# A change to a kernel

A Trainium2 kernel in raw Bass. Each change is traced through the code before it is run; then its result is given, and at the end why.

## The inputs

From the reference program:

~~~python
kernel_name = 'mk_early_fusion_d2_tok_img256_r4_3bea68'
~~~

The reference program's inputs, by name, type and shape:

~~~text
x: float32 [8, 3, 128, 128]
txt: float32 [8, 128, 64]
L0_tok_Wp: float32 [768, 64]
L0_tok_bp: float32 [64]
L0_tok_W1: float32 [2, 64]
L0_tok_b1: float32 [64]
L0_tok_W2: float32 [64, 64]
L0_tok_b2: float32 [64]
L0_attn_W_alpha: float32 [64, 64]
L0_attn_W_beta: float32 [64, 64]
L0_attn_W_unary: float32 [64, 64]
L0_attn_b_unary: float32 [64]
L0_attn_W_r: float32 [64, 64]
L0_ffn_ln1_w: float32 [64]
L0_ffn_ln2_w: float32 [64]
L0_ffn_wq: float32 [64, 64]
L0_ffn_wk: float32 [32, 64]
L0_ffn_wv: float32 [32, 64]
L0_ffn_wo: float32 [64, 64]
L0_ffn_router_w: float32 [8, 64]
L0_ffn_w1: float32 [8, 170, 64]
L0_ffn_w2: float32 [8, 64, 170]
L0_ffn_w3: float32 [8, 170, 64]
L1_attn_Wt: float32 [64, 32]
L1_attn_Wx: float32 [32, 64]
L1_attn_bh: float32 [32]
L1_attn_Wa: float32 [32, 1]
L1_attn_ba: float32 [1]
L1_ffn_Wr: float32 [64, 8]
L1_ffn_br: float32 [8]
L1_ffn_W1: float32 [8, 64, 128]
L1_ffn_b1: float32 [8, 128]
L1_ffn_W2: float32 [8, 128, 64]
L1_ffn_b2: float32 [8, 64]
L1_ffn_gamma: float32 [64]
L1_ffn_beta: float32 [64]
~~~

## The kernel

This version passes the check below. Parts that the changes do not touch are left out, as marked.

~~~python
from contextlib import ExitStack
import numpy as np
import concourse.bass as bass
from concourse import mybir
ALU = mybir.AluOpType
ACT = mybir.ActivationFunctionType
F32 = mybir.dt.float32
BF16 = mybir.dt.bfloat16
X = mybir.AxisListType.X
B = 8
CH, HW, PS = 3, 128, 16
NPS = HW // PS
NPATCH = NPS * NPS
TXT = 128
N = NPATCH + TXT
D = 64
P = N // 2
NT = 2 * B
TOK = B * N
KC = CH * PS * PS // 128
PAIRS = B // 2
CW = 2 * N
NH, NKV, HD = 4, 2, 16
NE, HID = 8, 170
HALL = NE * HID
MT = -(-HALL // 128)
MPAD = MT * 128
U = 32
IB = 128 // U
NCH = P // IB
RND = 8
FE = 128
CAP = float(-(-TOK * 5 // (4 * 8)))
NEG = -1e30
EARLY = 6
QK = (5, 0)
FILLS = 13
RSQ = {}
_at = 0
for _name, _n in (("z1", PAIRS), ("z2", PAIRS), ("xn", PAIRS), ("xr", 1), ("z3", PAIRS), ("z4", PAIRS), ("y", PAIRS)):
    RSQ[_name] = _at
    _at += _n
# ... lines 43 to 59 left out
def early_fusion(nc, patches, wpatch, txt, w64_d, wrrow, tok66, tok3, c128_d, b2_d, idb_d, sel_d, rep_d, mask_d, hot_d, out):
    qrows = nc.dram_tensor("qrows", (2, B, 3, P, U), BF16, kind="Internal").ap()
    with ExitStack() as ctx:
        def sb(name, shape, dt=F32):
            return ctx.enter_context(nc.sbuf_tensor(name, shape, dt))
        S = {n: ctx.enter_context(nc.semaphore(n)) for n in (
# ... lines 66 to 71 left out
            "xn", "rr", "z2", "xT_mm", "xT", "v_mm", "vall", "qk_mm", "rope_cs", "keys", "headq", "vb", "s_mm", "nmax", "p_exp", "pnorm",
            "pt_mm", "pt_sb0", "pt_sb1", "y_mm", "y_sb0", "y_sb1", "pr_mm", "x2",
            "xr", "rT_mm", "rT", "x_parts", "lg_mm", "lg_max", "lg_exp", "wp3", "wT_mm", "wT", "up0_mm", "up_mm", "silu", "bw", "hh",
            "dn_mm", "ym", "ymT_mm", "h2",
            "z3", "aT_mm", "aT", "q_mm", "k_mm", "qp", "kb", "kp", "bld_mm", "tanh", "al_mm", "al_sb", "amax", "aexp", "pn",
            "pt2_mm", "pt2", "c_mm", "h3",
            "z4", "fT_mm", "fT", "z_parts", "msum", "rl_mm", "rl_max", "rl_exp", "ld_mm", "r2max", "r2exp", "e2exp",
            "wd", "zb", "hb", "wdT_mm", "wdT", "b2w_mm", "dg", "wB_mm", "bB_mm", "wbc", "w2s", "e1_mm", "gelu", "e2_mm", "oT",
            "o_mm", "y_out")}
        w64 = sb("w64", [128, NW64])
        c128 = sb("c128", [128, NC128])
        xP = sb("xP", [128, KC, B * NPATCH])
        wpT = sb("wpT", [128, KC, D])
# ... lines 85 to 91 left out
        GT = sb("GT", [D, D])
        GC = sb("GC", [128, 2 * D])
        def w(name, lo=0, hi=None):
            at, n = W64[name]
            return w64[:, at + lo:at + (n if hi is None else hi)]
        def c(name):
            at, n = C128[name]
            return c128[:, at:at + n]
        ident = c("ident")
        H = sb("H", [P, NT, D])
        Z = sb("Z", [P, NT, D])
        Y = sb("Y", [P, NT, D])
        XH = sb("XH", [P, 2, NT, D])
        XN, HZ = XH[:, 0], XH[:, 1]
        XR = XH[:, :, :, :].rearrange("p a t d -> p (a t d)").rearrange("p (t a d) -> p t a d", a=2, d=D)
        V = XN
# ... lines 108 to 113 left out
        TA = sb("TA", [128, TOK])
        TB = sb("TB", [128, TOK])
        embS = sb("embS", [D, B * NPATCH])
        ZV = sb("ZV", [D, B * D])
        PB = sb("PB", [128, B, D])
# ... lines 119 to 121 left out
        SP_ = sb("SP_", [128, 2, 2, NH, 3 * P])
# ... lines 123 to 126 left out
        PT = SP_[0:P, 1]
# ... lines 128 to 139 left out
        QA = up_sb[:, :, :, :].rearrange("p a b n -> p (a b n)")[:, 0:TOK]
        kcs = up_sb[:, 2, :, :]
        NUP = 2 * HALL + NE * FE
        WUP = w64[:, W64["w1"][0]:W64["w1"][0] + NUP]
# ... lines 144 to 146 left out
        X11, X22, X31 = x3[:, 0, :], x3[:, 1, :], x3[:, 2, :]
# ... lines 148 to 151 left out
        RH = sb("RH", [3 * U + 6, B, 2, N], BF16)
        LQ_ = sb("LQ_", [128, B, NCH, 128], BF16)
        LQ = LQ_[0:3 * U + 6]
        TH = SP_[:, :, :, :, :].rearrange("p a b c d -> p (a b c d)")[:, 0:12 * CW].rearrange("p (s j n) -> p s j n", s=4, j=3)
        AL = headq[:, 0, :].rearrange("p (a n) -> p a n", a=2)
        ast = sb("ast", [128, 2, 4])
        PT2 = headq[0:P, 1, :].rearrange("p (a n) -> p a n", a=2)
        ms = sb("ms", [128, B])
        rt = sb("rt", [B, 16, NE])
        rs = sb("rs", [B, 24])
# ... lines 162 to 171 left out
        ps = ctx.enter_context(nc.psum_tensor("ps", [128, 8, 512], F32))
        def bank(i, rows, *dims):
            n = 1
            for x in dims:
                n *= x
            v = ps[0:rows, i, 0:n]
            if len(dims) == 2:
                v = v.rearrange("p (a b) -> p a b", a=dims[0])
            if len(dims) == 3:
                v = v.rearrange("p (a b c) -> p a b c", a=dims[0], b=dims[1])
            return v
        def mm(out_, lhsT, rhs, start=True, stop=True, **k):
            return nc.tensor.matmul(out_, lhsT, rhs, start=start, stop=stop, **k)
        def bc(ap, n):
            return ap.unsqueeze(2).to_broadcast([ap.shape[0], ap.shape[1], n])
        def after(eng, name, n):
            if not isinstance(n, int) or n > 0:
                eng.wait_ge(S[name], n)
# ... lines 190 to 215 left out
        def _(pool):
# ... lines 217 to 231 left out
            def rsqrt(n, out_, in_, eps):
                pool.wait_ge(S["var"], n)
                nc.gpsimd.tensor_scalar(out_, in_, eps, None, ALU.add).then_inc(S["veps"], 1)
                pool.wait_ge(S["veps"], n)
                half = mhalf[:, 0:out_.shape[1]]
                nc.gpsimd.tensor_tensor(out_, out_, half, ALU.pow).then_inc(S["rstd"], 1)
            def layer_rstd(name, c):
                rsqrt(RSQ[name] + c + 1, rstd[:, 4 * c:4 * c + 4], mv[:, 4 * c:4 * c + 4, 1], 1e-5)
            for g in range(PAIRS):
                layer_rstd("z1", g)
            pool.wait_ge(S["z1"], PAIRS)
            nc.gpsimd.tensor_tensor(HZ[:, :, :], H[:, :, :], Z[:, :, :], ALU.add).then_inc(S["hz1"], 1)
            for g in range(PAIRS):
                layer_rstd("z2", g)
# ... lines 246 to 248 left out
            pool.wait_ge(S["w_lead"], 2)
            nc.gpsimd.tensor_tensor(WUP[D:128], WUP[D:128], W12[D:128, :], ALU.subtract).then_inc(S["w_rest"], 1)
            pool.wait_ge(S["w_rest"], 1)
            for g in range(PAIRS):
# ... lines 253 to 255 left out
            def head_queries(g):
                after(pool, "s_mm", g * 2)
                nc.gpsimd.tensor_tensor(headq[:, :, :], QA[:, bass.ds(g * CW, CW)].unsqueeze(1).to_broadcast([128, NH, CW]),
                                        bc(c("head"), CW), ALU.mult).then_inc(S["headq"], 1)
            def values(g):
                after(pool, "y_mm", g * 2)
                nc.gpsimd.tensor_copy(Vb[:, :, :, :].rearrange("p t k e -> p (t k e)"),
                                      Vall[:, bass.ds(g * 4, 4), :, :].rearrange("p t k e -> p (t k e)")
                                      ).then_inc(S["vb"], 1)
# ... lines 265 to 269 left out
            pool.wait_ge(S["w_mid"], 1)
            nc.gpsimd.tensor_tensor(W13[D:128, :], WUP[D:128], W12[D:128, :], ALU.subtract).then_inc(S["w_parts"], 1)
            pool.wait_ge(S["w_parts"], 1)
            with pool.Fori(1, PAIRS) as g:
# ... lines 274 to 280 left out
        def _(act):
# ... lines 282 to 299 left out
            def feature_major(dst, done, ready):
                for g in range(PAIRS):
                    act.wait_ge(done, g + 1)
                    nc.scalar.copy(dst[0:D, g * CW:(g + 1) * CW], bank(g, D, CW)).then_inc(ready, 1)
# ... lines 304 to 338 left out
            for g in range(PAIRS):
                act.wait_ge(S["rT_mm"], g + 1)
                nc.scalar.copy(TA[0:D, g * CW:(g + 1) * CW], bank(g, D, CW))
                nc.scalar.copy(X11[:, g * CW:(g + 1) * CW], bank(g, 128, CW)).then_inc(S["rT"], 1)
            act.wait_ge(S["lg_max"], 1)
            nc.scalar.activation(pr[:, :, :], lg[:, :, :], ACT.Exp).then_inc(S["lg_exp"], 1)
            def silu_of(g, m):
                rows = min(128, HALL - 128 * m)
                after(act, "bw", g * MT + max(m - 1, 0))
                nc.scalar.activation(silu[0:rows, m % 2, :], ps[0:rows, 3 * (m % 2), 0:CW],
                                     ACT.Silu).then_inc(S["silu"], 1)
# ... lines 350 to 356 left out
            def silus(g):
                for m in range(MT):
                    act.wait_ge(S["up_mm"], g * MT + (m + 1))
                    silu_of(g, m)
                    if m == 1:
                        out_ready(g - 1)
            def out_ready(g):
                act.wait_ge(S["dn_mm"], g * MT + MT)
                nc.scalar.copy(ym[:, :], bank(6, 128, N)).then_inc(S["ym"], 1)
# ... lines 366 to 373 left out
            def softmax_exp(b):
                act.wait_ge(S["amax"], b + 1)
                for k in range(2):
                    last = nc.scalar.activation(AL[:, k, :], AL[:, k, :], ACT.Exp, bias=ast[:, k, 1:2],
                                                accum_out=ast[:, k, 2:3])
                last.then_inc(S["aexp"], 1)
            def tanhs(b):
                for r in range(RND):
                    act.wait_ge(S["bld_mm"], b * RND + (r + 1))
                    after(act, "al_mm", b * RND // 2 + r // 2 - 1)
                    nc.scalar.activation(TH[:, r % 4, :, :], ps[:, 3 * (r % 2):3 * (r % 2) + 3, 0:CW],
                                         ACT.Tanh).then_inc(S["tanh"], 1)
                    if r == 3 and b > 0:
                        softmax_exp(b - 1)
# ... lines 388 to 391 left out
            for g in range(PAIRS):
                act.wait_ge(S["fT_mm"], g + 1)
                nc.scalar.copy(X11[:, g * CW:(g + 1) * CW], bank(g, 128, CW))
                nc.scalar.copy(TA[:, g * CW:(g + 1) * CW], bank(g, 128, CW)).then_inc(S["fT"], 1)
            def gelus(g, experts=range(NE)):
                for e in experts:
                    act.wait_ge(S["e1_mm"], g * NE + (e + 1))
                    nc.scalar.activation(G1[:, g, e, :], ps[:, e % 4, 0:CW], ACT.Gelu, bias=c("b1")[:, e:e + 1]).then_inc(S["gelu"], 1)
            act.wait_ge(S["rl_max"], 1)
            nc.scalar.activation(rt[:, 1, :], rt[:, 0, :], ACT.Exp, accum_out=rs[:, 1:2]).then_inc(S["rl_exp"], 1)
            gelus(0)
            act.wait_ge(S["r2max"], 1)
            nc.scalar.activation(rt[:, 4, :], rt[:, 3, :], ACT.Exp, accum_out=rs[:, 3:4]).then_inc(S["r2exp"], 1)
            gelus(1)
            act.wait_ge(S["e2exp"], 1)
            nc.scalar.activation(rs[:, 11:12], rs[:, 10:11], ACT.Exp).then_inc(S["e2exp"], 1)
            gelus(2, range(6))
            act.wait_ge(S["wdT_mm"], 1)
            nc.scalar.copy(wdT[:, :], bank(5, NE, B)).then_inc(S["wdT"], 1)
            gelus(2, range(6, NE))
            act.wait_ge(S["b2w_mm"], 1)
            nc.scalar.copy(b2w[:, :], bank(6, B, D)).then_inc(S["wdT"], 1)
            gelus(3, range(3))
            act.wait_ge(S["bB_mm"], 1)
            nc.scalar.copy(bBC[:, :, :], bank(6, P, B, D)).then_inc(S["wbc"], 1)
            gelus(3, range(3, NE))
            for g in range(PAIRS):
                act.wait_ge(S["e2_mm"], g + 1)
                after(act, "o_mm", g - 1)
                nc.scalar.copy(oT[:, g % 2, :], bank(4 + g % 2, 128, N)).then_inc(S["oT"], 1)
        @block.vector
        def _(dve):
            count = [0]
            def link(ins, base=0, beside=None):
                count[0] += 1
                ins.then_inc(S["dve"], 1)
                if beside is not None:
                    unweighted(beside)
                dve.wait_ge(S["dve"], base + count[0])
            V_ = nc.vector
            def stats(src, name, g):
                for t in range(4 * g, 4 * g + 4):
                    last = V_.bn_stats(stat[:, t, :], src[:, t, :])
                link(last)
                for t in range(4 * g, 4 * g + 4):
                    last = V_.bn_aggr(mv[:, t, :], stat[:, t, :])
                last.then_inc(S["var"], 1)
            def centre(src, dst, name, g):
                dve.wait_ge(S["var"], RSQ[name] + g + 1)
                t = slice(4 * g, 4 * g + 4)
                V_.tensor_tensor(dst[:, t, :], src[:, t, :], bc(mv[:, t, 0], D), ALU.subtract).then_inc(S["ctr"], 1)
            def scaled(dst, name, g):
                dve.wait_ge(S["rstd"], RSQ[name] + g + 1)
                dve.wait_ge(S["ctr"], CTR[name] + g + 1)
                t = slice(4 * g, 4 * g + 4)
                return V_.tensor_tensor(dst[:, t, :], dst[:, t, :], bc(rstd[:, t], D), ALU.mult)
            CTR = {name: k * PAIRS for k, name in enumerate(("z1", "z2", "z3", "z4", "y"))}
            def norm(src, dst, name, done, chunks=range(PAIRS)):
                ready = []
                for g in chunks:
                    stats(src, name, g)
                    centre(src, dst, name, g)
                    if ready:
                        scaled(dst, name, ready[-1]).then_inc(S[done], 1)
                    ready.append(g)
                scaled(dst, name, ready[-1]).then_inc(S[done], 1)
# ... lines 458 to 475 left out
            link(last)
            link(V_.tensor_reduce(dg[:, :], Y[:, :, :], axis=X, op=ALU.add))
            link(V_.tensor_tensor(Y[:, :, :], V[:, :, :], bc(dg[:, :], D), ALU.mult))
            dve.wait_ge(S["ld_dup"], 16)
            V_.tensor_scalar(WUP[D:128, 0:2 * HALL], WUP[D:128, 0:2 * HALL], w("ln2")[D:128], None, ALU.mult).then_inc(S["dup_scaled"], 1)
            for q in range(2):
                dve.wait_ge(S["lo_mm"], q + 1)
                last = V_.tensor_tensor(Y[:, 8 * q:8 * q + 8, :], bank(2 + q, P, 8, D), Y[:, 8 * q:8 * q + 8, :],
                                        ALU.subtract)
            link(last)
            dve.wait_ge(S["hz1"], 1)
            V_.scalar_tensor_tensor(H[:, :, :], Y[:, :, :], 1.0 / N, HZ[:, :, :], ALU.mult, ALU.add).then_inc(S["h1"], 1)
            dve.wait_ge(S["h1"], 1)
            norm(H, Z, "z2", "z2")
# ... lines 490 to 510 left out
            def maxima(g, i, base=0):
                dve.wait_ge(S["s_mm"], g * 2 + (i + 1))
                V_.tensor_reduce(nmx[:, i, 0, :], ps[0:P, 4 * i:4 * i + 4, 0:P], axis=X, op=ALU.max)
                link(V_.tensor_reduce(nmx[:, i, 1, :], ps[0:P, 4 * i:4 * i + 4, P:3 * P], axis=X, op=ALU.max), base)
                V_.tensor_scalar(nmx[:, i, :, :], nmx[:, i, :, :], -(HD ** -0.5), None, ALU.mult).then_inc(S["nmax"], 1)
            def divide(g, i, base=0):
                dve.wait_ge(S["p_exp"], g * 2 + (i + 1))
                link(V_.reciprocal(asum[:, i, :, :], asum[:, i, :, :]), base)
                V_.tensor_tensor(Pex[:, i, :, 0:P], Pex[:, i, :, 0:P], bc(asum[:, i, 0, :], P), ALU.mult)
                V_.tensor_tensor(Pex[:, i, :, P:3 * P], Pex[:, i, :, P:3 * P], bc(asum[:, i, 1, :], N),
                                 ALU.mult).then_inc(S["pnorm"], 1)
            def residual(g, i):
                dve.wait_ge(S["pr_mm"], g * 2 + (i + 1))
                V_.tensor_tensor(Y[:, bass.ds(g * 4 + 2 * i, 2), :], bank(4 * i + 2, P, 2, D),
                                 Z[:, bass.ds(g * 4 + 2 * i, 2), :], ALU.add).then_inc(S["x2"], 1)
            def probs_0(g):
                dve.wait_ge(S["pt_mm"], g * 2 + 1)
                V_.tensor_copy(PT[:, 0, :, :], ps[0:P, 0:4, 0:3 * P]).then_inc(S["pt_sb0"], 1)
            def rows_0(g):
                dve.wait_ge(S["y_mm"], g * 2 + 1)
                V_.tensor_copy(yT[:, 0:N], ps[:, 0, 0:N]).then_inc(S["y_sb0"], 1)
            maxima(0, 0)
            b0 = count[0]
            CHB = 4
# ... lines 535 to 563 left out
            for g in range(PAIRS):
# ... lines 565 to 569 left out
                link(V_.tensor_copy(X22[:, cols], rest))
                V_.tensor_tensor(X31[0:D, cols], rest[0:D], X22[0:D, cols], ALU.subtract).then_inc(S["x_parts"], 1)
            dve.wait_ge(S["lg_mm"], 1)
            link(V_.tensor_reduce(sm[:, 0, :], bank(4, P, NT, NE), axis=X, op=ALU.max))
            V_.tensor_tensor(lg[:, :, :], bank(4, P, NT, NE), bc(sm[:, 0, :], NE), ALU.subtract).then_inc(S["lg_max"], 1)
            dve.wait_ge(S["lg_exp"], 1)
            link(V_.tensor_reduce(sm[:, 1, :], pr[:, :, :], axis=X, op=ALU.add))
            link(V_.reciprocal(sm[:, 1, :], sm[:, 1, :]))
            link(V_.tensor_tensor(pr[:, :, :], pr[:, :, :], bc(sm[:, 1, :], NE), ALU.mult))
            def unweighted(m):
                rows = min(128, HALL - 128 * m)
                dve.wait_ge(S["silu"], m + 1)
                V_.tensor_tensor(BW0[0:rows, m, :], silu[0:rows, m % 2, :], ps[0:rows, 3 * (m % 2) + 1, 0:CW],
                                 ALU.mult).then_inc(S["bw"], 1)
            rank = c("rank")[0:P].unsqueeze(1).to_broadcast([P, NT, NE])
            def first_max(src, dst, s):
                link(V_.tensor_reduce(s, src, axis=X, op=ALU.max))
                link(V_.tensor_tensor(dst, src, bc(s, NE), ALU.is_equal))
                link(V_.tensor_tensor(dst, dst, rank, ALU.mult))
                link(V_.tensor_reduce(s, dst, axis=X, op=ALU.max))
                link(V_.tensor_tensor(dst, dst, bc(s, NE), ALU.is_equal))
# ... lines 591 to 599 left out
            def split3(src, hi, mid, lo, rest):
                link(V_.tensor_copy(hi, src))
                link(V_.tensor_tensor(rest, src, hi, ALU.subtract))
                link(V_.tensor_copy(mid, rest))
                return V_.tensor_tensor(lo, rest, mid, ALU.subtract)
# ... lines 605 to 607 left out
            def add_mixture(g):
                dve.wait_ge(S["ymT_mm"], g + 1)
                V_.tensor_tensor(H[:, bass.ds(g * 4, 4), :].rearrange("p (i h) d -> p i h d", i=2),
                                 H[:, bass.ds(g * 4, 4), :].rearrange("p (i h) d -> p i h d", i=2),
                                 bank(7, P, 2, 2, D).rearrange("p h i d -> p i h d"), ALU.add).then_inc(S["h2"], 1)
            def weighted_0(m):
                rows = min(128, HALL - 128 * m)
                dve.wait_ge(S["up_mm"], m + 1)
                after(dve, "dn_mm", max(m - 1, 0))
                V_.tensor_tensor(hh[0:rows, m % 2, :], BW0[0:rows, m, :], ps[0:rows, 3 * (m % 2) + 2, 0:CW],
                                 ALU.mult).then_inc(S["hh"], 1)
# ... lines 619 to 649 left out
            def keys(g):
                cols = slice(g * CW, (g + 1) * CW)
                images = slice(2 * g, 2 * g + 2)
                def seen(ap):
                    return ap[:, cols].rearrange("p (b n) -> p b n", b=2)
                dve.wait_ge(S["kb"], g + 1)
                link(V_.tensor_copy(khi[:, cols], kb[:, cols]))
                for s in range(2):
                    V_.tensor_copy(RH[0:U, images, s, :], seen(khi[0:U]))
                link(V_.tensor_tensor(kb[:, cols], kb[:, cols], khi[:, cols], ALU.subtract))
                link(V_.tensor_copy(khi[:, cols], kb[:, cols]))
                for s in range(2):
                    V_.tensor_copy(RH[U:2 * U, images, s, :], seen(khi[U:2 * U]))
                for s in range(2):
                    last = V_.tensor_tensor(RH[2 * U:3 * U, images, s, :], seen(kb[2 * U:3 * U]),
                                            seen(khi[2 * U:3 * U]), ALU.subtract)
                last.then_inc(S["kp"], 1)
            keys(0)
# ... lines 668 to 673 left out
            def softmax(b):
                dve.wait_ge(S["al_mm"], (b + 1) * RND // 2)
                V_.tensor_scalar(AL, bank(6, 128, 2, N), c("ba"), None, ALU.add).then_inc(S["al_sb"], 1)
                dve.wait_ge(S["al_sb"], b + 1)
                link(V_.tensor_reduce(ast[:, :, 0], AL, axis=X, op=ALU.max))
                V_.tensor_scalar(ast[:, :, 1], ast[:, :, 0], -1.0, None, ALU.mult).then_inc(S["amax"], 1)
                dve.wait_ge(S["aexp"], b + 1)
                link(V_.reciprocal(ast[:, :, 3], ast[:, :, 2]))
                V_.tensor_tensor(AL, AL, bc(ast[:, :, 3], N), ALU.mult).then_inc(S["pn"], 1)
                dve.wait_ge(S["pt2_mm"], b + 1)
                rows = bank(7, P, 2, 256)
                V_.tensor_copy(PT2[:, :, 0:128], rows[:, :, 0:128])
                for odd in range(2):
                    last = V_.tensor_copy(
                        PT2[:, :, 128:N].rearrange("p t (k o q) -> p t k o q", o=2, q=IB)[:, :, :, odd, :],
                        rows[:, :, 128 + 64 * odd:N + 64 * odd].rearrange("p t (k o q) -> p t k o q", o=2, q=IB)[:, :, :, odd, :])
                last.then_inc(S["pt2"], 1)
                dve.wait_ge(S["c_mm"], b + 1)
                V_.tensor_tensor(H[:, bass.ds(b * 2, 2), :], bank(7, P, 2, D), H[:, bass.ds(b * 2, 2), :],
                                 ALU.add).then_inc(S["h3"], 1)
            softmax(0)
            for b in range(1, B):
                softmax(b)
                if b % 2:
                    dve.wait_ge(S["h3"], b + 1)
                    g = b // 2
                    t = slice(4 * g, 4 * g + 4)
                    stats(H, "z4", g)
                    centre(H, Z, "z4", g)
                    dve.wait_ge(S["rstd"], RSQ["z4"] + g + 1)
                    dve.wait_ge(S["ctr"], CTR["z4"] + g + 1)
                    for half in range(2):
                        V_.tensor_tensor(XR[:, t, half, :], Z[:, t, :], bc(rstd[:, t], D), ALU.mult)
                    scaled(Z, "z4", g).then_inc(S["z4"], 1)
            for g in range(PAIRS):
                dve.wait_ge(S["fT"], g + 1)
                last = V_.tensor_reduce(ms[0:D, 2 * g:2 * g + 2],
                                        TA[0:D, g * CW:(g + 1) * CW].rearrange("p (b n) -> p b n", b=2), axis=X, op=ALU.add)
            link(last)
            V_.tensor_scalar(ms[0:D, :], ms[0:D, :], 1.0 / N, None, ALU.mult).then_inc(S["msum"], 1)
            def parts(g):
                cols = slice(g * CW, (g + 1) * CW)
                dve.wait_ge(S["fT"], g + 1)
                link(V_.tensor_tensor(TA[:, cols], TA[:, cols], X11[:, cols], ALU.subtract))
                V_.tensor_copy(X31[D:128, cols], X11[D:128, cols])
                link(V_.tensor_copy(X22[:, cols], TA[:, cols]))
                V_.tensor_tensor(X31[0:D, cols], TA[0:D, cols], X22[0:D, cols], ALU.subtract).then_inc(S["z_parts"], 1)
            parts(0)
            dve.wait_ge(S["rl_mm"], 1)
            link(V_.tensor_reduce(rs[:, 0:1], bank(4, B, NE), axis=X, op=ALU.max))
            V_.tensor_scalar(rt[:, 0, :], bank(4, B, NE), rs[:, 0:1], None, ALU.subtract).then_inc(S["rl_max"], 1)
            dve.wait_ge(S["rl_exp"], 1)
            link(V_.reciprocal(rs[:, 1:2], rs[:, 1:2]))
            V_.tensor_scalar(rt[:, 2, :], rt[:, 1, :], rs[:, 1:2], None, ALU.mult).then_inc(S["wd"], 1)
            parts(1)
            dve.wait_ge(S["ld_mm"], 1)
            link(V_.tensor_scalar(rt[:, 5, :], bank(5, B, NE), float(N), None, ALU.mult))
            link(V_.reciprocal(rt[:, 5, :], rt[:, 5, :]))
            link(V_.tensor_scalar(rt[:, 5, :], rt[:, 5, :], CAP, 1.0, ALU.mult, ALU.min))
            link(V_.tensor_tensor(rt[:, 2, :], rt[:, 2, :], rt[:, 5, :], ALU.mult))
            link(V_.tensor_reduce(rs[:, 2:3], rt[:, 2, :], axis=X, op=ALU.max))
            V_.tensor_scalar(rt[:, 3, :], rt[:, 2, :], rs[:, 2:3], None, ALU.subtract).then_inc(S["r2max"], 1)
            parts(2)
            parts(3)
            dve.wait_ge(S["r2exp"], 1)
            link(V_.reciprocal(rs[:, 3:4], rs[:, 3:4]))
            link(V_.tensor_scalar(rt[:, 7, :], rt[:, 4, :], rs[:, 3:4], None, ALU.mult))
            def first_max8(src, dst, s):
                link(V_.tensor_reduce(s, src, axis=X, op=ALU.max))
                link(V_.tensor_scalar(dst, src, s, None, ALU.is_equal))
                link(V_.tensor_tensor(dst, dst, c("rank")[0:B], ALU.mult))
                link(V_.tensor_reduce(rs[:, 4:5], dst, axis=X, op=ALU.max))
                link(V_.tensor_scalar(dst, dst, rs[:, 4:5], None, ALU.is_equal))
            first_max8(rt[:, 7, :], rt[:, 8, :], rs[:, 5:6])
            link(V_.scalar_tensor_tensor(rt[:, 9, :], rt[:, 8, :], -2.0, rt[:, 7, :], ALU.mult, ALU.add))
            first_max8(rt[:, 9, :], rt[:, 10, :], rs[:, 6:7])
            V_.tensor_tensor(rs[:, 10:11], rs[:, 6:7], rs[:, 5:6], ALU.subtract).then_inc(S["e2exp"], 1)
            dve.wait_ge(S["e2exp"], 2)
            link(V_.tensor_scalar(rs[:, 12:13], rs[:, 11:12], 1.0, None, ALU.add))
            link(V_.scalar_tensor_tensor(rt[:, 11, :], rt[:, 10, :], rs[:, 11:12], rt[:, 8, :], ALU.mult, ALU.add))
            link(V_.reciprocal(rs[:, 12:13], rs[:, 12:13]))
            V_.tensor_scalar(rt[:, 12, :], rt[:, 11, :], rs[:, 12:13], None, ALU.mult).then_inc(S["wd"], 1)
            dve.wait_ge(S["wd"], 2)
            eye = ident[0:B, 0:B]
            V_.tensor_tensor(dgw[:, 0:B * NE].rearrange("p (b e) -> p b e", b=B),
                             rt[:, 12, :].unsqueeze(1).to_broadcast([B, B, NE]), bc(eye, NE), ALU.mult).then_inc(S["dg"], 1)
            V_.tensor_tensor(H[:, :, :], H[:, :, :], c("beta")[0:P].unsqueeze(1).to_broadcast([P, NT, D]),
                             ALU.add).then_inc(S["hb"], 1)
            dve.wait_ge(S["wB_mm"], 1)
            link(V_.tensor_copy(wBC[:, :, :], bank(7, 128, B, NE)))
            def scale_weights(b):
                V_.tensor_tensor(W2S[:, b, :, :], c("e2").rearrange("p (e d) -> p e d", e=NE),
                                 bc(wBC[:, b, :], D), ALU.mult).then_inc(S["w2s"], 1)
# ... lines 767 to 771 left out
            for b in range(2, B):
                scale_weights(b)
            dve.wait_ge(S["wbc"], 1)
            V_.tensor_tensor(Z[:, :, :].rearrange("p (b h) d -> p b h d", h=2),
                             Z[:, :, :].rearrange("p (b h) d -> p b h d", h=2),
                             bBC.unsqueeze(2).to_broadcast([P, B, 2, D]), ALU.add).then_inc(S["zb"], 1)
            dve.wait_ge(S["zb"], 1)
            dve.wait_ge(S["hb"], 1)
            def with_residual(g):
                dve.wait_ge(S["o_mm"], g + 1)
                V_.tensor_tensor(Y[:, 4 * g:4 * g + 4, :].rearrange("p (i h) d -> p i h d", i=2),
                                 Z[:, 4 * g:4 * g + 4, :].rearrange("p (i h) d -> p i h d", i=2),
                                 bank(6 + g % 2, P, 2, 2, D).rearrange("p h i d -> p i h d"), ALU.add).then_inc(S["fo"], 1)
            def marked(ins):
                count[0] += 1
                ins.then_inc(S["dve"], 1)
                return count[0]
            for g in range(PAIRS + 1):
                old = slice(4 * g - 4, 4 * g)
                if g < PAIRS:
                    with_residual(g)
# ... lines 793 to 808 left out
                if g:
                    dve.wait_ge(S["dve"], n_gamma)
                    V_.tensor_tensor(Y[:, old, :], Y[:, old, :], H[:, old, :], ALU.add).then_inc(S["y_out"], 1)
                if g < PAIRS:
                    centre(Y, Y, "y", g)
        @block.tensor
        def _(pe):
# ... lines 816 to 837 left out
            def transposes(src, ready, done, each=True):
                for g in range(PAIRS):
                    pe.wait_ge(ready, g + 1 if each else 1)
                    for t in range(4):
                        last = nc.tensor.transpose(bank(g, D, 4, P)[:, t, :], src[:, 4 * g + t, :], ident[0:P, 0:P])
                    last.then_inc(done, 1)
# ... lines 844 to 879 left out
            def scores(g, i):
                if i == 0:
                    pe.wait_ge(S["headq"], g + 1)
                after(pe, "x2", g * 2 + (i - 1))
                for h in range(NH):
                    for t in range(2):
                        a = i * N + t * P
                        mm(ps[0:P, 4 * i + h, t * P:t * P + (t + 1) * P], headq[:, h, a:a + P],
                           TB[:, bass.ds(g * CW + i * N, (t + 1) * P)], stop=False, skip_group_check=True)
                        last = mm(ps[0:P, 4 * i + h, 2 * t * P:(2 * t + 1) * P], idb[0:P, 0:P], mask[:, :],
                                  start=False, skip_group_check=True)
                last.then_inc(S["s_mm"], 1)
            def probs_to_keys(g, i):
                pe.wait_ge(S["pnorm"], g * 2 + (i + 1))
                for h in range(NH):
                    for at in (0, P, 2 * P):
                        last = nc.tensor.transpose(ps[0:P, 4 * i + h, at:at + P], Pex[:, i, h, at:at + P],
                                                   ident[0:P, 0:P])
                last.then_inc(S["pt_mm"], 1)
# ... lines 899 to 917 left out
            def attend(g):
                probs_to_keys(g, 0)
                weigh(g, 0)
                probs_to_keys(g, 1)
                scores(g + 1, 0)
                weigh(g, 1)
                scores(g + 1, 1)
# ... lines 925 to 940 left out
            def up(g, m):
                rows = min(128, HALL - 128 * m)
                bk = 3 * (m % 2)
                before = g * MT + max(m - 1, 0)
                for k, freed in ((0, "silu"), (1, "bw")):
                    after(pe, freed, before)
                    cols = slice(k * HALL + 128 * m, k * HALL + 128 * m + rows)
                    for n, (wp, xp) in enumerate(((W12, X11), (W12, X22), (W13, X31))):
                        last = mm(ps[0:rows, bk + k, 0:CW], wp[:, cols], xp[:, bass.ds(g * CW, CW)],
                                  start=(n == 0), stop=(n == 2))
                return last
            def spread_weights(g, m):
                rows = min(128, HALL - 128 * m)
                mm(ps[0:rows, 3 * (m % 2) + 2, 0:CW], sel[:, 128 * m:128 * m + rows],
                   wT[:, bass.ds(g * CW, CW)]).then_inc(S["up_mm"], 1)
            def down(g, m):
                rows = min(128, HALL - 128 * m)
                pe.wait_ge(S["hh"], g * MT + (m + 1))
                if m == 0:
                    after(pe, "ym", g)
                w2 = c("w2").rearrange("p (m d) -> p m d", m=MT)[0:rows, m, :]
                for i in range(2):
                    last = mm(ps[64 * i:64 * i + 64, 6, 0:N], w2, hh[0:rows, m % 2, i * N:(i + 1) * N],
                              start=(m == 0), stop=(m == MT - 1), skip_group_check=True)
                last.then_inc(S["dn_mm"], 1)
            def to_tokens(g):
                pe.wait_ge(S["ym"], g + 1)
                for t in range(2):
                    last = nc.tensor.transpose(bank(7, P, 2, 2 * D)[:, t, :], ym[:, t * P:(t + 1) * P], ident)
                last.then_inc(S["ymT_mm"], 1)
# ... lines 971 to 987 left out
            def mixture(g):
                down(g - 1, MT - 2)
                for m in range(MT):
                    up(g, m)
                    if m == 0:
                        down(g - 1, MT - 1)
                    if m >= 2:
                        down(g, m - 2)
                    spread_weights(g, m)
                    if m == 4:
                        to_tokens(g - 1)
# ... lines 999 to 1016 left out
            def build(b, r):
                after(pe, "tanh", b * RND + (r - 1))
                for j in range(3):
                    last = mm(ps[:, 3 * (r % 2) + j, 0:CW],
                              LQ[:, bass.ds(b, 1), RND * j + r, :].rearrange("p o q -> p (o q)"),
                              RH[:, bass.ds(b, 1), :, :].rearrange("p o s n -> p (o s n)"))
                last.then_inc(S["bld_mm"], 1)
            def contract(b, r):
                pe.wait_ge(S["tanh"], b * RND + (r + 2))
                if r == 0:
                    after(pe, "al_sb", b)
                for k, n in ((0, 0), (0, 1), (0, 2), (0, 3), (0, 4), (0, 5), (1, 2), (1, 3), (1, 0), (1, 1), (1, 4), (1, 5)):
                    quadrant = (n + 2 * k) % 4 if n > 3 else n
                    j, half = n % 3, n // 3
                    last = mm(ps[32 * quadrant:32 * quadrant + 32, 6, N * (n // 4):N * (n // 4) + N], was[:, r + k, :],
                              TH[:, (r + k) % 4, j, half * N:(half + 1) * N], start=(r + k == 0 and n < 4),
                              stop=(r + k >= RND - 2), skip_group_check=True)
                last.then_inc(S["al_mm"], 1)
            def keys_first(b):
                pe.wait_ge(S["pn"], b + 1)
                for t in range(2):
                    for k in range(2):
                        last = nc.tensor.transpose(bank(7, P, 2, 256)[:, t, 128 * k:128 * k + 128],
                                                   AL[:, k, t * P:(t + 1) * P], ident)
                last.then_inc(S["pt2_mm"], 1)
            def values(b):
                pe.wait_ge(S["pt2"], b + 1)
                for q in range(2):
                    for t in range(2):
                        last = mm(bank(7, P, 2, D)[:, q, :], PT2[:, t, q * P:(q + 1) * P],
                                  Z[:, bass.ds(b * 2 + t, 1), :].rearrange("p o d -> p (o d)"),
                                  start=(t == 0), stop=(t == 1))
                last.then_inc(S["c_mm"], 1)
# ... lines 1050 to 1073 left out
            for g in range(PAIRS):
                pe.wait_ge(S["z4"], g + 1)
                for t in range(4):
                    last = nc.tensor.transpose(bank(g, 128, 4, P)[:, t, :],
                                               XR[:, 4 * g + t, :, :].rearrange("p a d -> p (a d)"), ident[0:P, 0:P])
                last.then_inc(S["fT_mm"], 1)
            def hidden(g, experts=range(NE)):
                pe.wait_ge(S["z_parts"], g + 1)
                for e in experts:
                    after(pe, "gelu", g * NE + (e - 3))
                    cols = slice(2 * HALL + e * FE, 2 * HALL + (e + 1) * FE)
                    for n, (wp, xp) in enumerate(((W12, X11), (W12, X22), (W13, X31))):
                        last = mm(ps[:, e % 4, 0:CW], wp[:, cols], xp[:, g * CW:(g + 1) * CW], start=(n == 0), stop=(n == 2))
                    last.then_inc(S["e1_mm"], 1)
            pe.wait_ge(S["ld_row"], 16)
            pe.wait_ge(S["msum"], 1)
            mm(bank(4, B, NE), ms[:, :], w("wr")).then_inc(S["rl_mm"], 1)
            hidden(0)
            pe.wait_ge(S["wd"], 1)
            mm(bank(5, B, NE), ones[0:B, 0:B], rt[:, 2, :]).then_inc(S["ld_mm"], 1)
            hidden(1)
            hidden(2, range(6))
            pe.wait_ge(S["wd"], 2)
            nc.tensor.transpose(bank(5, NE, B), rt[:, 12, :], ident[0:B, 0:B]).then_inc(S["wdT_mm"], 1)
            hidden(2, range(6, NE))
            pe.wait_ge(S["dg"], 1)
            mm(bank(7, 128, B * NE), ones[0:B, :], dgw[:, 0:B * NE]).then_inc(S["wB_mm"], 1)
            pe.wait_ge(S["wdT"], 1)
            pe.wait_ge(S["ld_b2"], 16)
            mm(bank(6, B, D), wdT[:, :], b2s[:, :]).then_inc(S["b2w_mm"], 1)
            hidden(3, range(3))
            pe.wait_ge(S["dg"], 2)
            mm(bank(6, P, B * D), ones[0:B, 0:P], dgw[:, B * NE:]).then_inc(S["bB_mm"], 1)
            hidden(3, range(3, NE))
            pe.wait_ge(S["wbc"], 1)
            def mix(g):
                after(pe, "oT", g - 1)
                for i in range(2):
                    pe.wait_ge(S["w2s"], g * 2 + i + 1)
                    for e in range(NE):
                        last = mm(ps[64 * i:64 * i + 64, 4 + g % 2, 0:N], W2S[:, 2 * g + i, e, :],
                                  G1[:, g, e, i * N:(i + 1) * N],
                                  start=(e == 0), stop=(e == NE - 1), skip_group_check=True)
                last.then_inc(S["e2_mm"], 1)
            def mixed_to_tokens(g):
                pe.wait_ge(S["oT"], g + 1)
                after(pe, "fo", g - 1)
                for t in range(2):
                    last = nc.tensor.transpose(bank(6 + g % 2, P, 2, 2 * D)[:, t, :], oT[:, g % 2, t * P:(t + 1) * P],
                                               ident)
                last.then_inc(S["o_mm"], 1)
            pe.wait_ge(S["gelu"], PAIRS * NE)
            for g in range(PAIRS):
                mix(g)
                if g:
                    mixed_to_tokens(g - 1)
            mixed_to_tokens(PAIRS - 1)
_ARGS = ("patches", "wpatch", "txt", "w64", "wrrow", "tok66", "tok3", "c128", "b2", "idb", "sel", "rep", "mask", "hot")
def _layout(x, txt, L0_tok_Wp, L0_tok_bp, L0_tok_W1, L0_tok_b1, L0_tok_W2, L0_tok_b2, L0_attn_W_alpha,
            L0_attn_W_beta, L0_attn_W_unary, L0_attn_b_unary, L0_attn_W_r, L0_ffn_ln1_w, L0_ffn_ln2_w, L0_ffn_wq,
            L0_ffn_wk, L0_ffn_wv, L0_ffn_wo, L0_ffn_router_w, L0_ffn_w1, L0_ffn_w2, L0_ffn_w3, L1_attn_Wt,
            L1_attn_Wx, L1_attn_bh, L1_attn_Wa, L1_attn_ba, L1_ffn_Wr, L1_ffn_br, L1_ffn_W1, L1_ffn_b1,
# ... lines 1136 to 1138 left out
    def zeros(*s):
        return np.zeros(s, f)
    xp = a(x).reshape(B, CH, NPS, PS, NPS, PS).transpose(1, 3, 5, 0, 2, 4).reshape(KC, 128, B * NPATCH)
    d = {"patches": xp.transpose(1, 0, 2), "wpatch": a(L0_tok_Wp).reshape(KC, 128, D).transpose(1, 0, 2),
         "txt": a(txt)}
    wq, wk = a(L0_ffn_wq), a(L0_ffn_wk)
    def heads(wt, per, halves):
        o = zeros(D, 128)
        for h in range(NH):
            rows = wt[(h // per) * HD:(h // per + 1) * HD]
            for n, swap in enumerate(halves):
                at = 32 * h + n * HD
                o[:, at:at + HD] = (np.concatenate([rows[HD // 2:], rows[:HD // 2]]) if swap else rows).T
        return o
    cols = {"Wa": a(L0_attn_W_alpha), "Wb": a(L0_attn_W_beta),
            "Wu": np.concatenate([a(L0_attn_W_unary), a(L0_attn_b_unary)[:, None]], 1), "WrT": a(L0_attn_W_r).T,
            "ln1": a(L0_ffn_ln1_w)[:, None], "ln2": a(L0_ffn_ln2_w)[:, None],
# ... lines 1156 to 1158 left out
            "e1": a(L1_ffn_W1).transpose(1, 0, 2).reshape(D, NE * FE), "wr": a(L1_ffn_Wr)}
    d["w64"] = np.concatenate([cols[n] for n in W64], 1)
    d["wrrow"] = a(L1_ffn_br).reshape(1, NE)
    d["tok66"] = np.concatenate([a(L0_tok_W2), a(L0_tok_b2)[None], a(L0_tok_bp)[None]])
# ... lines 1163 to 1168 left out
    cos = np.tile(np.cos(ang), (half, 1))
    sin = np.tile(np.sin(ang) * np.where(np.arange(HD) < HD // 2, -1, 1)[:, None], (half, 1))
# ... lines 1171 to 1200 left out
def kernel(**inputs):
# ... lines 1202 to 1206 left out
    for name in _ARGS:
        arrays[f"in_{name}_dram"] = d[name]
        args.append(nc.dram_tensor(f"in_{name}_dram", d[name].shape, mybir.dt.from_np(d[name].dtype),
                                   kind="ExternalInput").ap())
    args.append(nc.dram_tensor("out_dram", (B, N, D), F32, kind="ExternalOutput").ap())
# ... lines 1212 to 1215 left out
~~~

## The check

Each version is built for the chip and then run in the instruction-level simulator with its race detector on. The run must end, and the outputs must be finite and agree with the reference within bounds. A version can fail by a data race, a semaphore race, a deadlock, NaN or inf, wrong values, a read of memory that it has not written, or a refusal by the build. The simulator fills memory that was never written with NaN and refuses most reads of bytes that still belong to an earlier tile.

## Change 1, to the kernel above

~~~diff
--- before.py
+++ after.py
@@ -75,7 +75,7 @@
             "dn_mm", "ym", "ymT_mm", "h2",
             "z3", "aT_mm", "aT", "q_mm", "k_mm", "qp", "kb", "kp", "bld_mm", "tanh", "al_mm", "al_sb", "amax", "aexp", "pn",
             "pt2_mm", "pt2", "c_mm", "h3",
-            "z4", "fT_mm", "fT", "z_parts", "msum", "rl_mm", "rl_max", "rl_exp", "ld_mm", "r2max", "r2exp", "e2exp",
+            "z4", "fT_mm", "fT", "z_parts", "msum", "rl_mm", "rl_max", "rl_exp", "ld_mm", "r2max", "r2exp", "p_less", "e2exp",
             "wd", "zb", "hb", "wdT_mm", "wdT", "b2w_mm", "dg", "wB_mm", "bB_mm", "wbc", "w2s", "e1_mm", "gelu", "e2_mm", "oT",
             "o_mm", "y_out")}
         w64 = sb("w64", [128, NW64])
@@ -399,22 +399,22 @@
                     nc.scalar.activation(G1[:, g, e, :], ps[:, e % 4, 0:CW], ACT.Gelu, bias=c("b1")[:, e:e + 1]).then_inc(S["gelu"], 1)
             act.wait_ge(S["rl_max"], 1)
             nc.scalar.activation(rt[:, 1, :], rt[:, 0, :], ACT.Exp, accum_out=rs[:, 1:2]).then_inc(S["rl_exp"], 1)
-            gelus(0)
             act.wait_ge(S["r2max"], 1)
             nc.scalar.activation(rt[:, 4, :], rt[:, 3, :], ACT.Exp, accum_out=rs[:, 3:4]).then_inc(S["r2exp"], 1)
+            act.wait_ge(S["p_less"], 1)
+            nc.scalar.activation(rt[:, 13, :], rt[:, 13, :], ACT.Exp).then_inc(S["e2exp"], 1)
+            gelus(0)
             gelus(1)
-            act.wait_ge(S["e2exp"], 1)
-            nc.scalar.activation(rs[:, 11:12], rs[:, 10:11], ACT.Exp).then_inc(S["e2exp"], 1)
-            gelus(2, range(6))
             act.wait_ge(S["wdT_mm"], 1)
             nc.scalar.copy(wdT[:, :], bank(5, NE, B)).then_inc(S["wdT"], 1)
-            gelus(2, range(6, NE))
+            gelus(2, range(2))
             act.wait_ge(S["b2w_mm"], 1)
             nc.scalar.copy(b2w[:, :], bank(6, B, D)).then_inc(S["wdT"], 1)
-            gelus(3, range(3))
+            gelus(2, range(2, 5))
             act.wait_ge(S["bB_mm"], 1)
             nc.scalar.copy(bBC[:, :, :], bank(6, P, B, D)).then_inc(S["wbc"], 1)
-            gelus(3, range(3, NE))
+            gelus(2, range(5, NE))
+            gelus(3)
             for g in range(PAIRS):
                 act.wait_ge(S["e2_mm"], g + 1)
                 after(act, "o_mm", g - 1)
@@ -691,6 +691,17 @@
                 dve.wait_ge(S["c_mm"], b + 1)
                 V_.tensor_tensor(H[:, bass.ds(b * 2, 2), :], bank(7, P, 2, D), H[:, bass.ds(b * 2, 2), :],
                                  ALU.add).then_inc(S["h3"], 1)
+            def feature_sums(g):
+                dve.wait_ge(S["fT"], g + 1)
+                return V_.tensor_reduce(ms[0:D, 2 * g:2 * g + 2],
+                                        TA[0:D, g * CW:(g + 1) * CW].rearrange("p (b n) -> p b n", b=2), axis=X, op=ALU.add)
+            def parts(g):
+                cols = slice(g * CW, (g + 1) * CW)
+                dve.wait_ge(S["fT"], g + 1)
+                link(V_.tensor_tensor(TA[:, cols], TA[:, cols], X11[:, cols], ALU.subtract))
+                V_.tensor_copy(X31[D:128, cols], X11[D:128, cols])
+                link(V_.tensor_copy(X22[:, cols], TA[:, cols]))
+                V_.tensor_tensor(X31[0:D, cols], TA[0:D, cols], X22[0:D, cols], ALU.subtract).then_inc(S["z_parts"], 1)
             softmax(0)
             for b in range(1, B):
                 softmax(b)
@@ -700,32 +711,24 @@
                     t = slice(4 * g, 4 * g + 4)
                     stats(H, "z4", g)
                     centre(H, Z, "z4", g)
+                    if g == PAIRS - 1:
+                        feature_sums(0)
+                        feature_sums(1)
                     dve.wait_ge(S["rstd"], RSQ["z4"] + g + 1)
                     dve.wait_ge(S["ctr"], CTR["z4"] + g + 1)
                     for half in range(2):
                         V_.tensor_tensor(XR[:, t, half, :], Z[:, t, :], bc(rstd[:, t], D), ALU.mult)
                     scaled(Z, "z4", g).then_inc(S["z4"], 1)
-            for g in range(PAIRS):
-                dve.wait_ge(S["fT"], g + 1)
-                last = V_.tensor_reduce(ms[0:D, 2 * g:2 * g + 2],
-                                        TA[0:D, g * CW:(g + 1) * CW].rearrange("p (b n) -> p b n", b=2), axis=X, op=ALU.add)
-            link(last)
+            feature_sums(2)
+            parts(0)
+            link(feature_sums(3))
             V_.tensor_scalar(ms[0:D, :], ms[0:D, :], 1.0 / N, None, ALU.mult).then_inc(S["msum"], 1)
-            def parts(g):
-                cols = slice(g * CW, (g + 1) * CW)
-                dve.wait_ge(S["fT"], g + 1)
-                link(V_.tensor_tensor(TA[:, cols], TA[:, cols], X11[:, cols], ALU.subtract))
-                V_.tensor_copy(X31[D:128, cols], X11[D:128, cols])
-                link(V_.tensor_copy(X22[:, cols], TA[:, cols]))
-                V_.tensor_tensor(X31[0:D, cols], TA[0:D, cols], X22[0:D, cols], ALU.subtract).then_inc(S["z_parts"], 1)
-            parts(0)
             dve.wait_ge(S["rl_mm"], 1)
             link(V_.tensor_reduce(rs[:, 0:1], bank(4, B, NE), axis=X, op=ALU.max))
             V_.tensor_scalar(rt[:, 0, :], bank(4, B, NE), rs[:, 0:1], None, ALU.subtract).then_inc(S["rl_max"], 1)
             dve.wait_ge(S["rl_exp"], 1)
             link(V_.reciprocal(rs[:, 1:2], rs[:, 1:2]))
             V_.tensor_scalar(rt[:, 2, :], rt[:, 1, :], rs[:, 1:2], None, ALU.mult).then_inc(S["wd"], 1)
-            parts(1)
             dve.wait_ge(S["ld_mm"], 1)
             link(V_.tensor_scalar(rt[:, 5, :], bank(5, B, NE), float(N), None, ALU.mult))
             link(V_.reciprocal(rt[:, 5, :], rt[:, 5, :]))
@@ -733,8 +736,7 @@
             link(V_.tensor_tensor(rt[:, 2, :], rt[:, 2, :], rt[:, 5, :], ALU.mult))
             link(V_.tensor_reduce(rs[:, 2:3], rt[:, 2, :], axis=X, op=ALU.max))
             V_.tensor_scalar(rt[:, 3, :], rt[:, 2, :], rs[:, 2:3], None, ALU.subtract).then_inc(S["r2max"], 1)
-            parts(2)
-            parts(3)
+            parts(1)
             dve.wait_ge(S["r2exp"], 1)
             link(V_.reciprocal(rs[:, 3:4], rs[:, 3:4]))
             link(V_.tensor_scalar(rt[:, 7, :], rt[:, 4, :], rs[:, 3:4], None, ALU.mult))
@@ -744,13 +746,17 @@
                 link(V_.tensor_tensor(dst, dst, c("rank")[0:B], ALU.mult))
                 link(V_.tensor_reduce(rs[:, 4:5], dst, axis=X, op=ALU.max))
                 link(V_.tensor_scalar(dst, dst, rs[:, 4:5], None, ALU.is_equal))
+            link(V_.tensor_reduce(rs[:, 7:8], rt[:, 7, :], axis=X, op=ALU.max))
+            V_.tensor_scalar(rt[:, 13, :], rt[:, 7, :], rs[:, 7:8], None, ALU.subtract).then_inc(S["p_less"], 1)
+            parts(2)
+            parts(3)
             first_max8(rt[:, 7, :], rt[:, 8, :], rs[:, 5:6])
             link(V_.scalar_tensor_tensor(rt[:, 9, :], rt[:, 8, :], -2.0, rt[:, 7, :], ALU.mult, ALU.add))
             first_max8(rt[:, 9, :], rt[:, 10, :], rs[:, 6:7])
-            V_.tensor_tensor(rs[:, 10:11], rs[:, 6:7], rs[:, 5:6], ALU.subtract).then_inc(S["e2exp"], 1)
-            dve.wait_ge(S["e2exp"], 2)
-            link(V_.tensor_scalar(rs[:, 12:13], rs[:, 11:12], 1.0, None, ALU.add))
-            link(V_.scalar_tensor_tensor(rt[:, 11, :], rt[:, 10, :], rs[:, 11:12], rt[:, 8, :], ALU.mult, ALU.add))
+            link(V_.tensor_tensor(rt[:, 11, :], rt[:, 8, :], rt[:, 10, :], ALU.add))
+            dve.wait_ge(S["e2exp"], 1)
+            link(V_.tensor_tensor(rt[:, 11, :], rt[:, 11, :], rt[:, 13, :], ALU.mult))
+            link(V_.tensor_reduce(rs[:, 12:13], rt[:, 11, :], axis=X, op=ALU.add))
             link(V_.reciprocal(rs[:, 12:13], rs[:, 12:13]))
             V_.tensor_scalar(rt[:, 12, :], rt[:, 11, :], rs[:, 12:13], None, ALU.mult).then_inc(S["wd"], 1)
             dve.wait_ge(S["wd"], 2)
@@ -1088,26 +1094,26 @@
             pe.wait_ge(S["ld_row"], 16)
             pe.wait_ge(S["msum"], 1)
             mm(bank(4, B, NE), ms[:, :], w("wr")).then_inc(S["rl_mm"], 1)
-            hidden(0)
+            hidden(0, range(2))
             pe.wait_ge(S["wd"], 1)
             mm(bank(5, B, NE), ones[0:B, 0:B], rt[:, 2, :]).then_inc(S["ld_mm"], 1)
+            hidden(0, range(2, NE))
             hidden(1)
-            hidden(2, range(6))
             pe.wait_ge(S["wd"], 2)
             nc.tensor.transpose(bank(5, NE, B), rt[:, 12, :], ident[0:B, 0:B]).then_inc(S["wdT_mm"], 1)
-            hidden(2, range(6, NE))
+            hidden(2, range(2))
             pe.wait_ge(S["dg"], 1)
             mm(bank(7, 128, B * NE), ones[0:B, :], dgw[:, 0:B * NE]).then_inc(S["wB_mm"], 1)
             pe.wait_ge(S["wdT"], 1)
             pe.wait_ge(S["ld_b2"], 16)
             mm(bank(6, B, D), wdT[:, :], b2s[:, :]).then_inc(S["b2w_mm"], 1)
-            hidden(3, range(3))
+            hidden(2, range(2, 5))
             pe.wait_ge(S["dg"], 2)
             mm(bank(6, P, B * D), ones[0:B, 0:P], dgw[:, B * NE:]).then_inc(S["bB_mm"], 1)
-            hidden(3, range(3, NE))
-            pe.wait_ge(S["wbc"], 1)
+            hidden(2, range(5, NE))
             def mix(g):
                 after(pe, "oT", g - 1)
+                pe.wait_ge(S["gelu"], (g + 1) * NE)
                 for i in range(2):
                     pe.wait_ge(S["w2s"], g * 2 + i + 1)
                     for e in range(NE):
@@ -1122,11 +1128,12 @@
                     last = nc.tensor.transpose(bank(6 + g % 2, P, 2, 2 * D)[:, t, :], oT[:, g % 2, t * P:(t + 1) * P],
                                                ident)
                 last.then_inc(S["o_mm"], 1)
-            pe.wait_ge(S["gelu"], PAIRS * NE)
-            for g in range(PAIRS):
+            mix(0)
+            hidden(3)
+            pe.wait_ge(S["wbc"], 1)
+            for g in range(1, PAIRS):
                 mix(g)
-                if g:
-                    mixed_to_tokens(g - 1)
+                mixed_to_tokens(g - 1)
             mixed_to_tokens(PAIRS - 1)
 _ARGS = ("patches", "wpatch", "txt", "w64", "wrrow", "tok66", "tok3", "c128", "b2", "idb", "sel", "rep", "mask", "hot")
 def _layout(x, txt, L0_tok_Wp, L0_tok_bp, L0_tok_W1, L0_tok_b1, L0_tok_W2, L0_tok_b2, L0_attn_W_alpha,
~~~

### Trace

1. The hunks.
- Semaphores: `p_less` added.
- Act: `gelus(0)` and `gelus(1)` move behind three Exps (waits `rl_max`, `r2max`, `p_less`). The third Exp works in place on `rt[:, 13, :]` and increments `e2exp`. The copies of `wdT`, `b2w`, `bBC` are re-interleaved with `gelus(2, ...)`.
- DVE: `feature_sums` (reads `TA`, writes `ms`) and `parts` are defined earlier.
- DVE: `feature_sums(0)`, `(1)` go inside the softmax loop at g = 3. Then `feature_sums(2)`, `parts(0)`, `link(feature_sums(3))`. `parts(1)` leaves its place after `wd`.
- DVE: `parts(1)` now follows `r2max`.
- DVE: new `rs[:, 7:8]`, `rt[:, 13, :]`, `p_less`; `parts(2)`, `parts(3)`; new top-two weights in `rt[:, 11, :]`, `rs[:, 12:13]`; the wait becomes `e2exp` >= 1.
- PE: `hidden` calls re-split around `ld_mm`, `wdT_mm`, `b2w_mm`, `bB_mm`. `mix` gains a `gelu` wait.
- PE: `mix(0)` before `hidden(3)`; the `wbc` wait moves after them.

2. Can `feature_sums(0)` and `(1)` get `fT` >= 1, 2 at b = 7? `fT` follows `fT_mm`, which follows `pe.wait_ge(S["z4"], g + 1)`. `z4` reached 1, 2, 3 at b = 1, 3, 5. PE reaches the transpose loop after its attention work, whose last printed product is `c_mm` 8; `softmax(7)` has already waited for that with `dve.wait_ge(S["c_mm"], b + 1)`. The sequencing lines 1050 to 1073 are left out. On the printed lines transposes for g = 0, 1, 2 need nothing DVE still owes, and g = 3 gets `z4` = 4 a few statements later. No cycle here.

3. `TA` and `ms` on DVE. `feature_sums(0)` reads columns 0:384 of `TA`; `parts(0)` overwrites them. Between the two lie `feature_sums(1)`, three multiplies and `feature_sums(2)`, with waits on `rstd` 4th chunk, `ctr` and `fT`, none of which names that reduce. The Trainium skill, PSUM page, gives the VectorE queue as strict FIFO; whether the detector accepts this same-engine write-after-read without a wait, the Trainium skill does not say. It stays a possible report. The read of `ms[0:D, :]` follows `link(feature_sums(3))`, the last of the four writers.

4. The chain to `ld_mm`, with numbers. `parts(0)` gives `z_parts` = 1, then `msum` = 1. PE issues `rl_mm`, then `hidden(0, range(2))`: the waits are `g * NE + (e - 3)` = -3, -2, which `after` skips (`n > 0` fails). `e1_mm` = 1, 2, banks 0, 1. DVE gives `rl_max`, Act `rl_exp`, DVE `wd` = 1, PE `ld_mm`, DVE `r2max`, then `parts(1)` gives `z_parts` = 2. All are met.

5. PE then runs `hidden(0, range(2, NE))`. e = 2, 3 have counts -1, 0, skipped; e = 4 waits `gelu` >= 1. Act issues no gelu before `p_less`. Does `p_less` need PE? It needs `r2exp` (Act, after `r2max`), then four DVE instructions with no PE wait. It fires, Act increments `e2exp` to 1 and starts `gelus(0)`. `gelu` climbs, PE finishes g = 0 (`e1_mm` = 8) and `hidden(1)` (first wait `gelu` >= 5, last >= 12, `e1_mm` = 16). Free of cycles.

6. Tail of the router. `wd` = 2 needs only `e2exp` >= 1. PE gives `wdT_mm`; Act, after `gelu` = 16, copies `wdT`. `hidden(2, range(2))` waits `z_parts` >= 3 and `gelu` >= 13, 14. `dg` 1, `wB_mm`, `wdT` 1, `b2w_mm` follow. Act does gelus 17, 18, then the `b2w` copy (`wdT` = 2). `hidden(2, range(2, 5))` waits 15, 16, 17. `dg` = 2 comes from lines 767 to 771, left out. `bB_mm`, then e = 5, 6, 7 wait 18, 19, 20; Act does gelus 19 to 21, `bBC`, 22 to 24. `mix(0)` needs `gelu` >= 8 and `w2s` 1, 2. `hidden(3)` waits 21 to 28 and `z_parts` = 4. Every printed wait is reachable.

7. Banks 0 to 3 are reused. The fT transposes write `bank(g, 128, 4, P)`, and Act reads each bank twice, the second copy carrying `fT`. Matmul e writes `ps[:, e % 4, 0:CW]` with no `gelu` wait for g = 0, e = 0 to 3. Is bank 3 drained before e = 3 writes it? PE waited `msum` >= 1, which follows `link(feature_sums(3))` and its `dve.wait_ge(S["fT"], 4)`. That wait closes all four banks. `X11` for chunk g is covered by the same count.

8. Banks 4 to 7.
- Bank 5: `ld_mm` output is read by a linked `tensor_scalar` before `wd` = 2, which the transpose waits for.
- Bank 4, `mix(0)`: DVE read it up to `rl_max`; `rl_max`, `rl_exp`, `wd` chain to PE. Ordered.
- Bank 5, `mix(1)`: the `wdT` copy is covered by `pe.wait_ge(S["wdT"], 1)`.
- Bank 4, `mix(2)`: `after(pe, "oT", 1)`; bank 5, `mix(3)`: `oT` >= 2.
- Bank 6, `mixed_to_tokens(0)`: Act's `bBC` read increments `wbc`, and `pe.wait_ge(S["wbc"], 1)` stands before the loop.
- Bank 7, `mixed_to_tokens(1)`: the linked `wBC` copy precedes every `w2s`, which `mix` waits for.
- Bank 6, `bB_mm` over the `b2w` copy rests on `dg` = 2, whose line is left out.

9. `G1` reads. `mix(g)` waits `gelu` >= 8, 16, 24, 32, exactly the writes of `G1[:, g]`. The removed `PAIRS * NE` wait is replaced. `mix(0)` now reads `G1[:, 0]` and `W2S` while `hidden(3)` still has to read `W12`, `W13`, `X11`, `X22`, `X31`. `W2S` writes were already concurrent with `hidden(3)`; its allocation and that of `G1` are left out, so aliasing is not shown.

10. New rows. `rt` is `[B, 16, NE]` and `rs` is `[B, 24]`, so row 13 and column 7 are in range, SBUF fp32. `rs[:, 7:8]` is written by a linked reduce of linked `rt[:, 7, :]`. `rt[:, 13, :]` is written with `p_less`, read and rewritten by Act with `e2exp`, then read after `dve.wait_ge(S["e2exp"], 1)`. `e2exp` now has one increment and one wait; `p_less` likewise. `rt[:, 8]` and `rt[:, 10]` end in links. The removed writes `rs[:, 10:12]` have no printed reader left.

11. Values. Old weights: with e = exp(p2 - p1), 1/(1+e) on the first expert and e/(1+e) on the second. New: row 13 is exp(p - p1), so 1 at the first mask and e at the second; the mask sum keeps those two, the reduce gives 1 + e, the reciprocal normalises. `rt[:, 9, :]` alters only the top entry, so p2 is unchanged. The formulas agree, and 1 + e >= 1 keeps the result finite.

12. `wd` and `wdT` each get two increments. `wd` 1 and 2 are both DVE, separated by `ld_mm`, which needs the first. `wdT` 2 needs `b2w_mm`, which waits for `wdT` 1. Each wait has one meaning. `rt[:, 2, :]` is rewritten only after `ld_mm`.

13. Weighing. No certain fault appears: no cycle, banks ordered, values equal. The possible one is the same-engine overwrite of `TA` in step 3. The riskiest new cross-engine access is `hidden(0)` e = 3 writing bank 3 without a `gelu` wait, closed by `pe.wait_ge(S["msum"], 1)` behind `fT` >= 4. The version is expected to pass.

Verdict before the run: it passes the check (chance of passing: 80 in 100).

### Result

The version failed with a data race.

~~~text
RaceCondition: Single-core race (core 0)
WRITE(TA) without proper synchronization with prior op READ(TA) which is DVE instruction #526, but this WRITE is only synchronized with DVE instructions through #525.
Prior Instruction I-1783 : DVE TensorReduce wait:S[fT]>=1 out=[dt.float32@ms_set:[[8, 64], [1, 2]]] in=[dt.float32@TA_set:[[1536, 64], [192, 2], [1, 192]]] op=AluOpType.add axis=AxisListType.X 
Current Instruction I-1796 : DVE TensorTensor wait:S[fT]>=1 out=[dt.float32@TA_set:[[1536, 128], [1, 384]]] in=[dt.float32@TA_set:[[1536, 128], [1, 384]], dt.bfloat16@xP_set:[[6144, 128], [1, 384]]] op=AluOpType.subtract  update:S[dve]++1
~~~

## Trying a fix

Step 3 found it: READ #526 is `feature_sums(0)`, and the WRITE in `parts(0)`, with `wait:S[fT]>=1`, is synchronized only through #525. Linking `feature_sums(2)` covers all three preceding reduces; `link(feature_sums(3))` already precedes the other `parts` calls.

~~~diff
--- before.py
+++ after.py
@@ -720,5 +720,5 @@
                         V_.tensor_tensor(XR[:, t, half, :], Z[:, t, :], bc(rstd[:, t], D), ALU.mult)
                     scaled(Z, "z4", g).then_inc(S["z4"], 1)
-            feature_sums(2)
+            link(feature_sums(2))
             parts(0)
             link(feature_sums(3))
~~~

The link waits for the third reduce on DVE, and with it the two before, just as the passing kernel's single `link(last)` covered four. `count` rises by one together with the `dve` increment, so later links stay matched, and no other engine is needed, so no cycle arises. What remains is a fault the race hid: `W2S` and `G1` are touched beside `hidden` calls, and their allocations are left out. Chance of passing: 88 in 100.

The patched version passed the check.

The run confirms the cause: the race is gone, and no fault that it hid showed in the check; it was not run on a chip. The patch cures the fault. The wait is wider than the fault: of the three reduces before it, only `feature_sums(0)` reads bytes that `parts(0)` overwrites. The rest of the change stays. The printed lines show no second place to mend.

## Why change 1 failed

The rule that decides the case comes from the message: here the write of `TA` in `parts(0)` must be synchronized with the earlier read of the same bytes in `feature_sums(0)`, on the same engine too. Before the change, `link(last)` after the four reduces and before `parts(0)` supplied that wait.

Harm on a chip is unsettled and not run. The VectorE queue is strict FIFO, as step 3 says. The Trainium skill, "VectorE: DVE Perf Modes", measures stale data for a read-after-write; the pair here is a write-after-read.

The trace in hindsight. Step 3 found the pair and saw that none of the waits between them "names that reduce", then left it: "It stays a possible report." Step 13 named it as the one possible fault and still forecast a pass. The unchecked assumption was that queue order alone would satisfy the detector for a same-engine overwrite.

Step 1 recorded the new sequence but did not list `link(last)` among the removed lines. Step 3 looked at links only for the later read of `ms`. The diff shows that `link(last)` also separated every reduce from `parts(0)`, and that its replacement sits one call too late.

Step 3's count of three multiplies holds: two write `XR` and one is in `scaled`, which repeats the `rstd` and `ctr` waits without adding cover. Step 13 calls the write of bank 3 by `hidden(0)` at e = 3 a new access. It is not new: before the change `hidden(0)` wrote that bank without a `gelu` wait too, behind the same `pe.wait_ge(S["msum"], 1)`.

To carry over. When DVE instructions are reordered around a completion wait such as `link`, list every read and overwrite of the same buffer that the wait used to separate, and check that a wait on the reader, or on a later compute instruction of that engine, either directly or through another engine's semaphore, or an explicit drain, still precedes the overwrite.
